# A change to a kernel

A Trainium2 kernel in raw Bass. Each change is traced through the code before it is run; then its result is given, and at the end why.

## The inputs

The reference program's inputs, by name, type and shape:

~~~text
x: float32 [64, 512, 512]
ctx_1024: float32 [64, 77, 512]
L0_xattn_Wq: float32 [512, 16, 32]
L0_xattn_Wk: float32 [512, 4, 32]
L0_xattn_Wv: float32 [512, 4, 32]
L0_xattn_Wo: float32 [32, 512]
L0_ffn_weight: float32 [512, 512]
L0_ffn_bias: float32 [512]
~~~

## The kernel

This version passes the check below. Parts that the changes do not touch are left out, as marked.

~~~python
from contextlib import ExitStack
import numpy as np
import concourse.bass as bass
from concourse import mybir
B, S, E = 64, 512, 512
CTX = 77
HEADS, GROUPS, D = 4, 4, 32
HD = HEADS * D
P = 128
EC = E // P
TPB = S // P
NP_ = B * TPB // 2
NT = B * TPB
SC = HEADS * CTX
VC = D + 2
HALF = P // 2
CHUNKS = 3
CR = -(-SC // CHUNKS)
STARTS = [min(c * CR, SC - P) for c in range(CHUNKS)]
CROWS = B * CTX
CT = CROWS // P
CLAST = CROWS - CT * P
XS = 4
UN = 2 * XS
GRP = NP_ // UN
SLOTS = 16
KEPT = SLOTS
RING = SLOTS // XS
ZEROED = 8
BR = 9
KFIRST = 8
CRING = 12
ORING = 8
WC = 2 * HD + HEADS
WQ_SUM, WQ_MEAN, WQ_CENTRE = 9, 14, 16
FW_SUM, FW_MEAN, FW_CUT, FW_TERN = 13, 19, 21, 22
BIAS_ROWS = 17
FW_T = FW_TERN + 4
KV_AHEAD = (14, 20)
X_AHEAD = (28, 32, 35, 38)
PROJ, ROPE, SCORE, VALUE, HEAD, RESID, STAT, RSTD = range(8)
BACK = RSTD - SCORE
EPS = 1e-5
MAGIC = float(12582912 + 0x6600)
HALF_OFFSET = 1536.0
ROPE_BASE = 10000.0
def segments():
    out = []
    for c, start in enumerate(STARTS):
        for h in range(HEADS):
            lo, hi = max(c * CR, CTX * h), min(c * CR + CR, SC, CTX * (h + 1))
            if lo < hi:
                assert c <= h <= c + 1
                out.append((c, lo - start, hi - lo, h, lo - CTX * h))
    return out
def build(nc, x, ctx_in, wq, wk, wv, wo, fw, fb, ident_d, qcos_d, qsin_d, kcos_d, ksin_d, out):
    F32, F32R = mybir.dt.float32, mybir.dt.float32r
    F16, BF16 = mybir.dt.float16, mybir.dt.bfloat16
    ALU, ACT, AX = mybir.AluOpType, mybir.ActivationFunctionType, mybir.AxisListType
    SEGS = segments()
    K_DMAS, V_DMAS = HEADS, len(SEGS)
# ... lines 62 to 65 left out
    with stack:
        def sb(name, shape, dt=F32):
            return stack.enter_context(nc.sbuf_tensor(name, shape, dt))
        def sem(name):
            return stack.enter_context(nc.semaphore(name))
        k_scr = nc.dram_tensor("k_scr", (P, CROWS), F32, kind="Internal").ap()
        v_scr = nc.dram_tensor("v_scr", (CROWS, HEADS, VC), F32, kind="Internal").ap()
        x_sb = sb("x_sb", [P, XS, TPB, E])
        with nc.sbuf_tensor("wkv_parts", [P, 2, EC, WC], F32R) as wkv_r, \
                nc.sbuf_tensor("cT_parts", [P, 2, 2, EC, P], F32R) as cT_parts:
            pass
        PARTS = 2 * EC * WC + 2 * 2 * EC * P
        x1_sb = sb("x1_sb", [P, SLOTS * TPB * E])
        xT_sb = sb("xT_sb", [P, 2, EC, P])
        q_sb = sb("q_sb", [P, 2 * HD])
# ... lines 81 to 85 left out
        pT_sb = sb("pT_sb", [P, 2, CHUNKS * P])
        pv_sb = sb("pv_sb", [P, 2, HEADS, VC])
        pw_sb = sb("pw_sb", [P, 2, HEADS, D + 1])
        pw2_sb = sb("pw2_sb", [P, 2, 2, D + 1])
        o_sb = sb("o_sb", [P, 2, D + 1])
# ... lines 91 to 95 left out
        bn_sb = sb("bn_sb", [P, 2, 2, 6])
        mv_sb = sb("mv_sb", [P, UN, 2, 3])
# ... lines 98 to 101 left out
        rinv_sb = sb("rinv_sb", [P, 2, HEADS])
# ... lines 103 to 105 left out
        mean1 = sb("mean1", [P, NT])
# ... lines 107 to 121 left out
        at = [PARTS]
        def early(*shape):
            n = int(np.prod(shape))
            v = x1_sb[:, at[0]:at[0] + n]
            at[0] += n
            names = "abcd"[:len(shape)]
            return v.rearrange(f"p ({' '.join(names)}) -> p {' '.join(names)}",
                               **{k: s for k, s in zip(names, shape)})
# ... lines 130 to 161 left out
        xT_ps, y_ps, sc_ps, pT_ps = (
            stack.enter_context(nc.psum_tensor(n, [P, 2, 512], F32)) for n in ("xT_ps", "y_ps", "sc_ps", "pT_ps"))
        bank = [ps[:, n, :] for ps in (xT_ps, y_ps, sc_ps, pT_ps) for n in range(2)]
        def rows_of(ps, at0, n):
            return ps[:, :, at0:at0 + n * HALF].rearrange("p h (c r) -> p c h r", c=n)
        def scores():
            return sc_ps[:, :, 0:SC].rearrange("p n (h a) -> p n h a", a=CTX)
        ident_in, ktable_in, krest_in, qtable_in = (
            sem(n) for n in ("ident_in", "ktable_in", "krest_in", "qtable_in"))
        wq_in, wkv_in, wo_in, wo_rest_in, fw_in, fb_in = (
            sem(n) for n in ("wq_in", "wkv_in", "wo_in", "wo_rest_in", "fw_in", "fb_in"))
        c_in = [sem(f"c_in{n}") for n in range(CRING)]
        k_out = [sem(f"k_out{n}") for n in range(ORING)]
        v_out = [sem(f"v_out{n}") for n in range(ORING)]
        x_in = [sem(f"x_in{n}") for n in range(UN)]
        k_in = [sem(f"k_in{n}") for n in range(2)]
        v_in = [sem(f"v_in{n}") for n in range(2)]
        x1_out = [sem(f"x1_out{n}") for n in range(XS)]
        x1_in = [sem(f"x1_in{n}") for n in range(XS)]
        y_out = [sem(f"y_out{n}") for n in range(XS)]
        zeroed = sem("zeroed")
        prep = sem("prep")
        wo_ready, fsum_ready, fsum_done, f_tern = (
            sem(n) for n in ("wo_ready", "fsum_ready", "fsum_done", "f_tern"))
        fT_done, fT_copied = sem("fT_done"), sem("fT_copied")
        cT_done, cT_copied, kv_done, kr_ready, v_copied, kT_done, kT_copied = (
            sem(n) for n in ("cT_done", "cT_copied", "kv_done", "kr_ready", "v_copied",
                             "kT_done", "kT_copied"))
        k_copied, k_mul = sem("k_copied"), sem("k_mul")
        whi_ready, wlo_ready, wvb_ready, clo_ready = (
            sem(n) for n in ("whi_ready", "wlo_ready", "wvb_ready", "clo_ready"))
        rs_ready = sem("rs_ready")
        xT_done, xT_copied_t, q_done, q_copied = (
            sem(n) for n in ("xT_done", "xT_copied_t", "q_done", "q_copied"))
        rope_mul, qr_ready, qT_done, qT_copied = (
            sem(n) for n in ("rope_mul", "qr_ready", "qT_done", "qT_copied"))
        sc_done, mx_ready, sub_done, exp_done_t = (
            sem(n) for n in ("sc_done", "mx_ready", "sub_done", "exp_done_t"))
        pT_done, pT_copied_t, pv_done, pv_copied = (
            sem(n) for n in ("pT_done", "pT_copied_t", "pv_done", "pv_copied"))
        rinv_ready, o_part, o_ready, os_ready, wq_mean, wq_centred = (
            sem(n) for n in ("rinv_ready", "o_part", "o_ready", "os_ready", "wq_mean", "wq_centred"))
        wq_summed = sem("wq_summed")
        oT_done, oT_copied, y_done, added_t, sq_done, amax_done = (
            sem(n) for n in ("oT_done", "oT_copied", "y_done", "added_t", "sq_done", "amax_done"))
        bn_step, mv_ready, mean_ready = sem("bn_step"), sem("mv_ready"), sem("mean_ready")
        mid, var_ready, scale_T, scale_row, scale_B, scale_ready, bias_ready = (
            sem(n) for n in ("mid", "var_ready", "scale_T", "scale_row", "scale_B",
                             "scale_ready", "bias_ready"))
        quant_01, quant_23, qT2_done, qT2_copied, ffn_half, ffn_done, mean_added, sum_done_t = (
            sem(n) for n in ("quant_01", "quant_23", "qT2_done", "qT2_copied", "ffn_half", "ffn_done", "mean_added", "sum_done_t"))
        def at_least(eng, s, n):
            if isinstance(n, int) and n <= 0:
                return
            eng.wait_ge(s, n)
        def steps(eng, step):
            for k in range(UN):
                step(k, k, 0)
            with eng.Fori(1, GRP) as g:
                for k in range(UN):
                    step(g * UN + k, k, g)
            for k in range(RSTD):
                step(NP_ + k, k, GRP)
        def stage(i, k, g, lag):
            if isinstance(i, int) and not 0 <= i - lag < NP_:
                return None
            return i - lag, (k - lag) % UN, g + (k - lag) // UN
        def x1_at(kj, gj, t=None):
            off = (gj % RING) * (UN * 2 * E) + kj * 2 * E
            if t is None:
                return x1_sb[:, bass.ds(off, 2 * E)]
            return x1_sb[:, bass.ds(off + t * E, E)]
        def x1_turn(g, k):
            return ((g + (B - KEPT) // XS) % RING) * (XS * TPB * E) + k * TPB * E
        def stat_of(a, j, t, back):
            return a[:, bass.ds((j - SLOTS if back else j + B - KEPT) * TPB + t, 1)]
        def rs2_of(j, t, back):
            return rs_flat[:, bass.ds(((j - SLOTS if back else j + B - KEPT) * TPB + t) * 2 + 4 * BACK + 1, 1)]
        def wv_cols(part):
            return wkv_r[:, part, :, HD:WC].rearrange("p c (h d) -> p c h d", h=HEADS)
        def wv_part(part):
            return wv_cols(part)[:, :, :, 0:D]
        def wv_mean(part):
            return wv_cols(part)[:, :, :, D]
        block = stack.enter_context(nc.Block())
        @block.sync
        def _(sp):
# ... lines 249 to 263 left out
            def x_load(b):
                for n in range(2):
                    sp.dma_start(x_sb[:, b, 2 * n:2 * n + 2, :], xv[b, :, 2 * n:2 * n + 2, :])\
                      .then_inc(x_in[2 * b + n], 16)
            def k_step(b, k):
                for h in range(HEADS):
                    sp.dma_start(k_blk[D * h:D * h + D, k % 2, CTX * h:CTX * h + CTX],
                                 k_scr[D * h:D * h + D, bass.ds(b * CTX, CTX)]).then_inc(k_in[k % 2], 16)
            def v_step(b, k, segs):
                for c, r, n, h, a in segs:
                    sp.dma_start(v_blk[r:r + n, k % 2, c, h, :], v_scr[bass.ds(b * CTX + a, n), h, :])\
                      .then_inc(v_in[k % 2], 16)
            def k_fetch(b, k):
                at_least(sp, sc_done, 2 * (b - 2) + 2)
                k_step(b, k)
            def v_fetch(b, k):
                at_least(sp, pv_done, 2 * (b - 2) + 2)
                v_step(b, k, SEGS)
# ... lines 282 to 284 left out
            for j in range(CT + 3):
# ... lines 286 to 305 left out
                elif j == 11:
                    sp.dma_start(fbias, fb.unsqueeze(0).broadcast_to([BR, E])).then_inc(fb_in, 16)
                    sp.dma_start(qcos[:, :, :], qcos_d).then_inc(qtable_in, 16)
                    sp.dma_start(qsin[:, :, :], qsin_d).then_inc(qtable_in, 16)
# ... lines 310 to 324 left out
            def batch_step(b, k, g, store=True):
                for n in range(2):
                    at_least(sp, added_t, 4 * (b - XS) + 2 * n + 2)
                    sp.dma_start(x_sb[:, k, 2 * n:2 * n + 2, :].rearrange("p t e -> p (t e)"),
                                 xv[bass.ds(b, 1), :, 2 * n:2 * n + 2, :].rearrange("b p t e -> p (b t e)"))\
                      .then_inc(x_in[2 * k + n], 16)
                if store:
                    store_x1(b - XS, k, g - 1)
            def store_x1(b, k, g):
                sp.dma_start(ov[bass.ds(b, 1)].rearrange("b p t e -> p (b t e)"),
                             x1_sb[:, bass.ds((g % RING) * (XS * TPB * E) + k * TPB * E, TPB * E)])\
                  .then_inc(x1_out[k], 16)
# ... lines 337 to 349 left out
            def result_out(g, k, b):
                sp.wait_ge(sum_done_t, (g * XS + k) * TPB + TPB)
                sp.dma_start(ov[bass.ds(b, 1)].rearrange("b p t e -> p (b t e)"),
                             x1_sb[:, bass.ds(x1_turn(g, k), TPB * E)]).then_inc(y_out[k], 16)
            def x1_back(g, k):
                sp.wait_ge(y_out[k], (g - RING) * 16 + 16)
                sp.dma_start(x1_sb[:, bass.ds(x1_turn(g, k), TPB * E)],
                             ov[bass.ds(g * XS + k - SLOTS, 1)].rearrange("b p t e -> p (b t e)"))\
                  .then_inc(x1_in[k], 16)
            for k in range(XS):
                sp.wait_ge(x1_out[k], 16 * RING + 16 * ((B - KEPT) // XS))
            LAG = 2
# ... lines 362 to 379 left out
        def _(pool):
# ... lines 381 to 389 left out
            def swapped(ap):
                return ap.rearrange("p (a b) -> p a b", b=2)[:, :, ::-1]
            def ctx_step(j, n, rows=P):
                pool.wait_ge(k_copied, j + 1)
                at_least(pool, kr_ready, j - 1)
                for table, dst in ((kcos, ka_sb), (ksin, kb_sb)):
                    row = table[0:rows, bass.ds(j, 1), :]
                    pool.tensor_tensor(dst[0:rows, n, :].rearrange("p (h d) -> p h d", h=HEADS),
                                       ks_sb[0:rows, n, :].rearrange("p (h d) -> p h d", h=HEADS),
                                       row.broadcast_to([rows, HEADS, D]), ALU.mult).then_inc(k_mul, 1)
                at_least(pool, kT_done, j - 1)
                pool.wait_ge(k_mul, 2 * j + 2)
                pool.tensor_tensor(kr_sb[0:rows, n, :].rearrange("p (a b) -> p a b", b=2),
                                   ka_sb[0:rows, n, :].rearrange("p (a b) -> p a b", b=2),
                                   swapped(kb_sb[0:rows, n, :]), ALU.add).then_inc(kr_ready, 1)
            pool.wait_ge(ktable_in, 32)
            for j in range(CT + 1):
                if j == KFIRST:
                    pool.wait_ge(krest_in, 32)
                ctx_step(j, j % 2, P if j < CT else CLAST)
            pool.wait_ge(qtable_in, 32)
            def step(i, k, g):
                proj, rope, score, value, head, resid, stat, rstd = (stage(i, k, g, lag) for lag in range(RSTD + 1))
                if rope:
                    j, kj, gj = rope
                    at_least(pool, qr_ready, j)
                    pool.wait_ge(q_copied, j + 1)
                    half = slice(2 * (kj % 2), 2 * (kj % 2) + 2)
                    def turned(table, dst):
                        pool.tensor_tensor(dst[:, :].rearrange("p (t h d) -> p t h d", t=2, h=HEADS),
                                           q_sb[:, :].rearrange("p (t h d) -> p t h d", t=2, h=HEADS),
                                           table[:, half, :].unsqueeze(2).broadcast_to([P, 2, HEADS, D]),
                                           ALU.mult).then_inc(rope_mul, 1)
                    turned(qcos, qa_sb)
                if score or rstd:
                    at = slice(0 if score else 1, 2 if rstd else 1)
                    js, ks = i - SCORE, (k - SCORE) % UN
                    if score:
                        pool.wait_ge(mv_ready, 2 * score[0] + 2)
                    if rstd:
                        pool.wait_ge(sq_done, 2 * rstd[0] + 2)
                    pool.tensor_tensor(ve_sb[:, k % 2, :, at], mv_sb[:, ks, :, 1:3][:, :, at], eps_sb[:, :, at],
                                       ALU.add).then_inc(var_ready, 1)
                if rope:
                    turned(qsin, qb_sb)
                if score or rstd:
                    pool.wait_ge(var_ready, js + 1)
                    pool.tensor_tensor(rs_sb[:, bass.ds(js, 1), :, at].rearrange("p a t n -> p (a t) n"),
                                       ve_sb[:, k % 2, :, at], mhalf[:, :, at], ALU.pow).then_inc(rs_ready, 1)
                if rope:
                    j, kj, gj = rope
                    at_least(pool, qT_done, j - 1)
                    pool.wait_ge(rope_mul, 2 * j + 2)
                    pool.tensor_tensor(qr_sb[:, kj % 2, :].rearrange("p (a b) -> p a b", b=2),
                                       qa_sb[:, :].rearrange("p (a b) -> p a b", b=2),
                                       swapped(qb_sb[:, :]), ALU.add).then_inc(qr_ready, 1)
                if head:
                    j, kj, gj = head
                    pool.wait_ge(rinv_ready, j + 1)
                    pool.tensor_tensor(pw_sb[:, :, :, :].rearrange("p t h d -> p (t h) d"),
                                       pv_sb[:, :, :, 0:D + 1].rearrange("p t h d -> p (t h) d"),
                                       rinv_sb[:, :, :].rearrange("p t h -> p (t h)").unsqueeze(2)
                                       .broadcast_to([P, 2 * HEADS, D + 1]), ALU.mult).then_inc(o_part, 1)
                if head:
                    j, kj, gj = head
                    pool.wait_ge(o_part, 2 * j + 1)
                    pool.tensor_tensor(pw2_sb[:, :, :, :], pw_sb[:, :, 0:2, :], pw_sb[:, :, 2:4, :],
                                       ALU.add).then_inc(o_part, 1)
                    at_least(pool, oT_done, j)
                    pool.wait_ge(o_part, 2 * j + 2)
                    pool.tensor_tensor(os_sb[:, :, 0, :], pw2_sb[:, :, 0, 0:D], pw2_sb[:, :, 1, 0:D],
                                       ALU.add).then_inc(o_ready, 1)
                    pool.tensor_tensor(o_sb[:, :, :], pw2_sb[:, :, 0, :], pw2_sb[:, :, 1, :],
                                       ALU.add).then_inc(o_ready, 1)
                    pool.wait_ge(o_ready, 2 * j + 2)
                    pool.tensor_tensor(os_sb[:, :, 1, :], o_sb[:, :, 0:D], os_sb[:, :, 0, :].bitcast(F32),
                                       ALU.subtract).then_inc(os_ready, 1)
                    pool.tensor_tensor(mean1[:, bass.ds(2 * j, 2)], o_sb[:, :, D], mv_sb[:, kj, :, 0],
                                       ALU.add).then_inc(mean_ready, 1)
            steps(pool, step)
        @block.scalar
        def _(act):
            act.dma_start(wo4[0:D, :], wo).then_inc(wo_in, 16)
            act.wait_ge(wkv_in, 32)
            act.activation(wkv_r[:, 0, :, 0:HD], wkv[:, :, 0, :], ACT.Copy).then_inc(whi_ready, 1)
            act.activation(wv_part(0), wv_raw, ACT.Copy).then_inc(whi_ready, 1)
            def ctx_step(j, m, rows=P):
                act.wait_ge(cT_done, j + 1)
                at_least(act, kv_done, j - 1)
                act.activation(cT_r[m][:, 0, :, 0:rows],
                               bank[m][:, :].rearrange("p (c r) -> p c r", c=EC)[:, :, 0:rows],
                               ACT.Copy).then_inc(cT_copied, 1)
            def ctx_late(j, rows=P):
                m, n = j % 2, j % ORING
                act.wait_ge(kv_done, j + 1)
                at_least(act, k_mul, 2 * (j - 1))
                act.activation(ks_sb[0:rows, m, :], bank[2 + m][0:rows, 0:HD], ACT.Copy).then_inc(k_copied, 1)
                at_least(act, v_out[n], 16 * (j // ORING))
                act.activation(v_sb[0:rows, n, :, 0:D + 1],
                               bank[2 + m][0:rows, HD:WC].rearrange("p (h d) -> p h d", h=HEADS),
                               ACT.Copy).then_inc(v_copied, 1)
            def keys_out(j, rows=P):
                m, n = j % 2, j % ORING
                act.wait_ge(kT_done, j + 1)
                at_least(act, k_out[n], 16 * (j // ORING))
                act.activation(kT_sb[:, n, 0:rows], bank[4 + m][:, 0:rows], ACT.Copy, scale=D ** -0.5)\
                   .then_inc(kT_copied, 1)
            ctx_step(0, 0)
            for j in range(CT + 3):
# ... lines 499 to 505 left out
                if (j - FW_T) % 3 == 0 and 0 <= o < EC:
                    act.wait_ge(fT_done, o + 1)
                    act.activation(wT[:, :, o * P:(o + 1) * P],
                                   bank[6 + o % 2][:, 0:E // 2].bitcast(F16).rearrange("p (c r) -> p c r", c=EC),
                                   ACT.Copy).then_inc(fT_copied, 1)
            def step(i, k, g):
                proj, rope, score, value, head, resid, stat, rstd = (stage(i, k, g, lag) for lag in range(RSTD + 1))
                def square(t):
                    j, kj, gj = stat
                    act.wait_ge(added_t, 2 * j + t + 1)
                    at_least(act, sq_done, 2 * j + t)
                    act.activation(sq_sb[:, :], x1_at(kj, gj, t), ACT.Square, scale=E ** -0.5,
                                   accum_out=mv_sb[:, (kj + BACK) % UN, t, 2:3]).then_inc(sq_done, 1)
                if head:
                    j, kj, gj = head
                    act.wait_ge(pv_done, j + 1)
                    at_least(act, o_part, 2 * j)
                    act.activation(pv_sb[:, :, :, :].rearrange("p t h d -> p (t h d)"),
                                   bank[6][:, 0:2 * HEADS * VC], ACT.Copy).then_inc(pv_copied, 1)
                if score:
                    j, kj, gj = score
                    act.wait_ge(qT_done, j + 1)
                    if resid:
                        act.wait_ge(oT_done, resid[0] + 1)
                    at_least(act, sc_done, j)
                    act.activation(qT_sb[:, :].rearrange("p (c h r) -> p c h r", c=2, h=2), rows_of(sc_ps, SC, 2),
                                   ACT.Copy).then_inc(qT_copied, 1)
                if resid:
                    j, kj, gj = resid
                    act.wait_ge(oT_done, j + 1)
                    at_least(act, y_done, j)
                    act.activation(oT_sb[:, :].rearrange("p (c h r) -> p c h r", c=1, h=2), rows_of(sc_ps, SC + P, 1),
                                   ACT.Copy).then_inc(oT_copied, 1)
                if proj:
                    j, kj, gj = proj
                    act.wait_ge(xT_done, j + 1)
                    at_least(act, q_done, j)
                    for t in range(2):
                        act.activation(xT_sb[:, t, :, :].rearrange("p c (h r) -> p c h r", h=2),
                                       rows_of(xT_ps, t * E // 2, EC), ACT.Copy).then_inc(xT_copied_t, 1)
                    if isinstance(j, int) and j == 0:
                        keys_out(CT, CLAST)
                if value:
                    j, kj, gj = value
                    act.wait_ge(pT_done, j + 1)
                    at_least(act, pv_done, j)
                    for t in range(2):
                        act.activation(pT_sb[:, t, :].rearrange("p (c h r) -> p c h r", c=CHUNKS, h=2),
                                       rows_of(pT_ps, t * CHUNKS * HALF, CHUNKS), ACT.Copy).then_inc(pT_copied_t, 1)
                if stat:
                    square(0)
                if score:
                    j, kj, gj = score
                    act.wait_ge(rs_ready, j + 1)
                    act.wait_ge(sub_done, j + 1)
                    for t in range(2):
                        act.activation(e_sb[:, kj % 2, t, :], e_sb[:, kj % 2, t, :], ACT.Exp,
                                       scale=rs_sb[:, bass.ds(j, 1), t, 0]).then_inc(exp_done_t, 1)
                if proj:
                    j, kj, gj = proj
                    act.wait_ge(q_done, j + 1)
                    at_least(act, rope_mul, 2 * j)
                    act.activation(q_sb[:, :], bank[0][:, 0:2 * HD], ACT.Copy).then_inc(q_copied, 1)
                if stat:
                    square(1)
            steps(act, step)
            act.wait_ge(scale_ready, 1)
            act.wait_ge(mean_ready, NP_)
            def quantise(g, k, back):
                j = g * XS + k
                if back:
                    act.wait_ge(x1_in[k], (g - RING) * 16 + 16)
                at_least(act, qT2_done, 2 * j - 1)
                for t in range(2):
                    act.activation(qm_sb[:, 0, t, :], x1_sb[:, bass.ds(x1_turn(g, k) + t * E, E)], ACT.Copy,
                                   bias=MAGIC, scale=rs2_of(j, t, back)).then_inc(quant_01, 1)
            def quantise_2(g, k, back):
                j = g * XS + k
                at_least(act, qT2_done, 2 * j)
                act.activation(qm_sb[:, 1, 0, :], x1_sb[:, bass.ds(x1_turn(g, k) + 2 * E, E)], ACT.Copy,
                               bias=MAGIC, scale=rs2_of(j, 2, back)).then_inc(quant_23, 1)
            def add_mean(g, k, ts, back):
                j = g * XS + k
                for t in ts:
                    at_least(act, sum_done_t, 4 * (j - 2) + t + 1)
                    act.activation(u_sb[:, k % 2, t, :], x1_sb[:, bass.ds(x1_turn(g, k) + t * E, E)], ACT.Identity,
                                   bias=stat_of(mean1, j, t, back)).then_inc(mean_added, 1)
            def turn(g, k, back):
                j = g * XS + k
                left = B - j if isinstance(j, int) else B
                mean_back = not isinstance(j, int) or j + 1 >= SLOTS
                if left > 2:
                    quantise(g + (k + 2) // XS, (k + 2) % XS, back)
                if left > 1:
                    add_mean(g + (k + 1) // XS, (k + 1) % XS, (0, 1), mean_back)
                if left > 2:
                    quantise_2(g + (k + 2) // XS, (k + 2) % XS, back)
                if left > 1:
                    add_mean(g + (k + 1) // XS, (k + 1) % XS, (2, 3), mean_back)
# ... lines 605 to 616 left out
        def _(dve):
            done = [0]
            def then(ins):
                done[0] += 1
                ins.then_inc(prep, 1)
                dve.wait_ge(prep, done[0])
            def low_ctx(j, m, rows=P):
                dve.wait_ge(cT_copied, j + 1)
                dve.tensor_tensor(cT_r[m][:, 1, :, 0:rows],
                                  bank[m][:, :].rearrange("p (c r) -> p c r", c=EC)[:, :, 0:rows],
                                  cT_r[m][:, 0, :, 0:rows].bitcast(F32), ALU.subtract).then_inc(clo_ready, 1)
# ... lines 628 to 630 left out
            dve.wait_ge(ident_in, 16)
            dve.tensor_scalar(wo_t[0:D, 0:D], ident[0:D, 0:D], wo_m[0:D, 0:1], None, ALU.mult).then_inc(wo_ready, 1)
            dve.wait_ge(fsum_done, 1)
            then(dve.tensor_copy(wbar[:, :], bank[6][:, 0:D]))
# ... lines 635 to 654 left out
            for j in range(CT + 3):
# ... lines 656 to 662 left out
                elif j == WQ_SUM + 2:
                    dve.tensor_tensor(wq_sum, wq_sum, wq_groups[3], ALU.add).then_inc(wq_summed, 1)
                if FW_SUM <= j < FW_SUM + EC:
                    c = j - FW_SUM
# ... lines 667 to 669 left out
                    if c == EC - 1:
                        dve.tensor_reduce(cols[:, 0:1], fsum4, AX.X, ALU.add).then_inc(fsum_ready, 1)
                if j == WQ_CENTRE:
                    dve.wait_ge(wq_mean, 1)
# ... lines 674 to 691 left out
                elif j == BIAS_ROWS + 3:
                    then(dve.tensor_tensor(fbias, fbias, bpart16, ALU.subtract))
                    then(dve.scalar_tensor_tensor(out=brow[0:BR, :], in0=fbias, scalar=rcol[:, 5:6],
                                                  in1=brow[0:BR, :], op0=ALU.mult, op1=ALU.add))
                if j == FW_CUT:
                    dve.wait_ge(fsum_done, 2)
                    then(dve.tensor_scalar(cols[:, 1:2], bank[6][:, HD:HD + 1], 1.0 / (E * E), None, ALU.mult))
                    dve.tensor_scalar(cols[:, 2:3], cols[:, 1:2], 0.5, None, ALU.mult).then_inc(prep, 1)
                    done[0] += 1
                    then(dve.tensor_scalar(cols[:, 3:4], cols[:, 1:2], -0.5, None, ALU.mult))
                    then(dve.tensor_copy(ident16[:, :], ident[:, :]))
                o, part = (j - FW_TERN) // 3, (j - FW_TERN) % 3
                if 0 <= o < EC:
                    if part == 0:
                        then(dve.tensor_scalar(fpos[:, o, :], fw_sb[:, o, :], cols[:, 2:3], None, ALU.is_gt))
                    elif part == 1:
                        then(dve.tensor_scalar(fneg[:, o, :], fw_sb[:, o, :], cols[:, 3:4], None, ALU.is_lt))
                    else:
                        dve.tensor_tensor(w16[:, o, :], fpos[:, o, :], fneg[:, o, :], ALU.subtract).then_inc(f_tern, 1)
            def step(i, k, g):
                proj, rope, score, value, head, resid, stat, rstd = (stage(i, k, g, lag) for lag in range(RSTD + 1))
                if head:
                    j, kj, gj = head
                    dve.wait_ge(pv_copied, j + 1)
                    dve.reciprocal(rinv_sb[:, :, :], pv_sb[:, :, :, D + 1]).then_inc(rinv_ready, 1)
                if score:
                    j, kj, gj = score
                    at_least(dve, pT_done, j - 1)
                    if rope:
                        dve.wait_ge(bn_step, 2 * rope[0] + 2)
                    dve.wait_ge(sc_done, j + 1)
                    dve.tensor_reduce(mx_sb[:, :, :, :].rearrange("p n t h -> p n (t h)"), scores(),
                                      AX.X, ALU.max).then_inc(mx_ready, 1)
                if rope:
                    j, kj, gj = rope
                    if not score:
                        dve.wait_ge(bn_step, 2 * j + 2)
                    for t in range(2):
                        dve.bn_aggr(mv_sb[:, kj, t, 0:2], bn_sb[:, kj % 2, t, :]).then_inc(mv_ready, 1)
                if score:
                    j, kj, gj = score
                    dve.wait_ge(mx_ready, j + 1)
                    dve.tensor_tensor(e_sb[:, kj % 2, :, :].rearrange("p t (n h a) -> p n t h a", n=2, a=CTX),
                                      scores().rearrange("p n (t h) a -> p n t h a", t=2),
                                      mx_sb[:, :, :, :].unsqueeze(4).broadcast_to([P, 2, 2, HEADS // 2, CTX]),
                                      ALU.subtract).then_inc(sub_done, 1)
                if proj:
                    j, kj, gj = proj
                    dve.wait_ge(x_in[kj], gj * 16 + 16)
                    dve.bn_stats(bn_sb[:, kj % 2, 0, :], x_sb[:, kj // 2, 2 * (kj % 2), :]).then_inc(bn_step, 1)
                if resid:
                    j, kj, gj = resid
                    if kj % 2 == 0:
                        dve.wait_ge(x1_out[kj // 2], gj * 16 + 16)
                    for t in range(2):
                        dve.wait_ge(y_done, j + 1)
                        dve.scalar_tensor_tensor(out=x1_at(kj, gj, t), in0=x_sb[:, kj // 2, 2 * (kj % 2) + t, :],
                                                 scalar=mv_sb[:, kj, t, 0:1], in1=y_ps[:, t, :],
                                                 op0=ALU.subtract, op1=ALU.add).then_inc(added_t, 1)
                if stat:
                    j, kj, gj = stat
                    dve.wait_ge(added_t, 2 * j + 2)
                    dve.tensor_reduce(amax[:, bass.ds(2 * j, 2)],
                                      x1_at(kj, gj).rearrange("p (t e) -> p t e", t=2), AX.X, ALU.max,
                                      apply_absolute_value=True).then_inc(amax_done, 1)
                if proj:
                    j, kj, gj = proj
                    dve.bn_stats(bn_sb[:, kj % 2, 1, :], x_sb[:, kj // 2, 2 * (kj % 2) + 1, :]).then_inc(bn_step, 1)
            steps(dve, step)
            done[0] = 0
            def mids(ins):
                done[0] += 1
                ins.then_inc(mid, 1)
                dve.wait_ge(mid, done[0])
            dve.wait_ge(amax_done, NP_)
            dve.wait_ge(rs_ready, NP_ + BACK)
            rs2_all = rs_sb[:, BACK:NP_ + BACK, :, 1]
            mids(dve.tensor_tensor(st_a.rearrange("p (a t) -> p a t", t=2),
                                   amax[:, :].rearrange("p (a t) -> p a t", t=2), rs2_all, ALU.mult))
            dve.tensor_reduce(cols[:, 2:3], st_a, AX.X, ALU.max).then_inc(scale_T, 1)
            dve.wait_ge(scale_row, 1)
            dve.tensor_reduce(row_sb[0:1, 0:1], bank[0][0:1, 0:P], AX.X, ALU.max).then_inc(scale_B, 1)
            dve.wait_ge(scale_row, 2)
            mids(dve.tensor_scalar(cols[:, 4:5], bank[1][:, 0:1], 1.0 / 127.0, None, ALU.mult))
            dve.tensor_tensor(cols[:, 6:7], cols[:, 1:2], cols[:, 4:5], ALU.mult).then_inc(mid, 1)
            done[0] += 1
            mids(dve.reciprocal(cols[:, 5:6], cols[:, 4:5]))
            dve.tensor_scalar(cols[:, 6:7], cols[:, 6:7], 1e-30, None, ALU.max).then_inc(mid, 1)
            done[0] += 1
            dve.tensor_scalar(rs2_all, rs2_all, cols[:, 5:6], None, ALU.mult).then_inc(scale_ready, 1)
            dve.wait_ge(mid, done[0])
            a, a1, a2, part, row = (cols[0:BR, 3:4], rcol[:, 6:7], rcol[:, 7:8], a16[:, :], rcol[:, 3:4])
# ... lines 784 to 794 left out
            dve.tensor_copy(brow[HALF:HALF + BR, :], brow[0:BR, :])
            dve.tensor_copy(bones[HALF:HALF + BR, :], bones[0:BR, :]).then_inc(bias_ready, 1)
            def unoffset(j, m, par):
                dve.wait_ge(qT2_done, 2 * j + m + 1)
                ps = (xT_ps, y_ps)[m]
                dve.tensor_scalar(q16T_sb[:, 4 * par + 2 * m:4 * par + 2 * m + 2, :, :].rearrange("p t c (n r) -> p (t c) n r", n=2),
                                  ps[:, :, 0:E // 2].bitcast(F16).rearrange("p n (b r) -> p b n r", r=HALF),
                                  -HALF_OFFSET, None, ALU.add).then_inc(qT2_copied, 1)
            def add(g, k, t):
                j = g * XS + k
                dve.wait_ge(mean_added, 4 * j + t + 1)
                if t % 2 == 0:
                    dve.wait_ge(ffn_done, 2 * j + t // 2 + 1)
                dve.scalar_tensor_tensor(out=x1_sb[:, bass.ds(x1_turn(g, k) + t * E, E)], in0=bank[4 + t][:, :],
                                         scalar=cols[:, 6:7], in1=u_sb[:, k % 2, t, :], op0=ALU.mult,
                                         op1=ALU.add).then_inc(sum_done_t, 1)
            def quantise(g, k, back):
                j = g * XS + k
                if back:
                    dve.wait_ge(x1_in[k], (g - RING) * 16 + 16)
                at_least(dve, qT2_done, 2 * j)
                dve.tensor_scalar(qm_sb[:, 1, 1, :], x1_sb[:, bass.ds(x1_turn(g, k) + 3 * E, E)],
                                  rs2_of(j, 3, back), MAGIC, ALU.mult, ALU.add).then_inc(quant_23, 1)
            def turn(g, k, back):
                j = g * XS + k
                left = B - j if isinstance(j, int) else B
                for m in range(2):
                    if left > 1:
                        unoffset(j + 1, m, (k + 1) % 2)
                    if m == 1 and left > 2:
                        quantise(g + (k + 2) // XS, (k + 2) % XS, back)
                    for t in range(2):
                        add(g, k, 2 * m + t)
# ... lines 828 to 839 left out
        def _(pe):
            pe.wait_ge(ident_in, 16)
            def ctx_T(j, rows=P):
                n = j % CRING
                pe.wait_ge(c_in[n], j // CRING * 16 + 16)
                at_least(pe, clo_ready, j - 1)
                for c in range(EC):
                    last = pe.transpose(bank[j % 2][:, c * P:c * P + rows],
                                        ctx_sb[0:rows, n, c * P:(c + 1) * P], ident[0:rows, 0:rows])
                last.then_inc(cT_done, 1)
            def ctx_kv(j, n, rows=P):
                m = n % 2
                at_least(pe, v_copied, j - 1)
                pe.wait_ge(clo_ready, j + 1)
                for n, (a, b) in enumerate(((0, 1), (1, 0), (0, 0))):
                    for c in range(EC):
                        last = pe.matmul(bank[2 + m][0:rows, 0:WC], cT_r[m][:, a, c, 0:rows], wkv_r[:, b, c, :],
                                         start=n == 0 and c == 0, stop=n == 2 and c == EC - 1)
                last.then_inc(kv_done, 1)
            def ctx_kT(j, n, rows=P):
                m = n % 2
                pe.wait_ge(kr_ready, j + 1)
                at_least(pe, kT_copied, j - 1)
                pe.transpose(bank[4 + m][:, 0:rows], kr_sb[0:rows, m, :], ident[0:rows, 0:rows])\
                  .then_inc(kT_done, 1)
# ... lines 865 to 905 left out
            def held(done_by, n, count, more):
                if isinstance(n, int):
                    pe.wait_ge(done_by, n)
                else:
                    pe.wait_ge(done_by, count)
                    pe.reg_add(count, count, more)
            def halves(ps, at0, src):
                for n in range(2):
                    lo, hi = n * HALF, (n + 1) * HALF
                    last = pe.transpose(ps[0:src.shape[1], n, at0:at0 + HALF], src[lo:hi, :], ident[lo:hi, lo:hi])
                return last
            def step(i, k, g):
                proj, rope, score, value, head, resid, stat, rstd = (stage(i, k, g, lag) for lag in range(RSTD + 1))
                if proj:
                    pe.wait_ge(x_in[proj[1]], proj[2] * 16 + 16)
                if score or resid:
                    at_least(pe, sub_done, min(i - SCORE, NP_) if isinstance(i, int) else i - SCORE)
# ... lines 923 to 933 left out
                if proj:
# ... lines 935 to 937 left out
                    for t in range(2):
                        for c in range(EC):
                            last = halves(xT_ps, (t * EC + c) * HALF,
                                          x_sb[:, kj // 2, 2 * (kj % 2) + t, c * P:(c + 1) * P])
                    last.then_inc(xT_done, 1)
                    if isinstance(j, int) and j == 0:
                        ctx_kT(CT, CT % 4, CLAST)
                if value:
# ... lines 946 to 948 left out
                    for t in range(2):
                        for c, start in enumerate(STARTS):
                            last = halves(pT_ps, (t * CHUNKS + c) * HALF, e_sb[:, kj % 2, t, start:start + P])
                    last.then_inc(pT_done, 1)
                if score:
                    j, kj, gj = score
                    slot = kj // 2 % 2
                    if kj % 2 == 0:
# ... lines 957 to 960 left out
                    for t in range(2):
                        for n in range(2):
                            lo, hi, w = n * HALF, (n + 1) * HALF, SC // 2
                            last = pe.matmul(sc_ps[:, n, t * w:(t + 1) * w], qT_sb[lo:hi, t * P:(t + 1) * P],
                                             k_blk[lo:hi, slot, n * w:(n + 1) * w], start=True, stop=True)
                    last.then_inc(sc_done, 1)
                if resid:
                    j, kj, gj = resid
                    at_least(pe, added_t, 2 * j)
                    pe.wait_ge(oT_copied, j + 1)
                    for w in range(2):
                        for t in range(2):
                            rows = slice(t * HALF, (t + 1) * HALF)
                            last = pe.matmul(y_ps[:, t, :], oT_sb[rows, :], wst[rows, w, :], start=w == 0, stop=w == 1)
                    last.then_inc(y_done, 1)
                if proj:
                    j, kj, gj = proj
                    pe.wait_ge(xT_copied_t, 2 * j + 2)
                    for t in range(2):
                        for c in range(EC):
                            last = pe.matmul(bank[0][:, t * HD:(t + 1) * HD], xT_sb[:, t, c, :], wqs[:, c, :],
                                             start=c == 0, stop=c == EC - 1)
                    last.then_inc(q_done, 1)
                if value:
                    j, kj, gj = value
                    slot = kj // 2 % 2
                    if kj % 2 == 0:
                        pe.wait_ge(v_in[slot], gj * (2 * V_DMAS * 16) + (kj // 4 + 1) * (V_DMAS * 16))
                    pe.wait_ge(pT_copied_t, 2 * j + 2)
                    for t in range(2):
                        for c in (0, 2, 1):
                            at0 = (t * HEADS + c) * VC
                            last = pe.matmul(bank[6][:, at0:at0 + 2 * VC], pT_sb[:, t, c * P:(c + 1) * P],
                                             v_blk[:, slot, c, c:c + 2, :].rearrange("p h d -> p (h d)"),
                                             start=c == 0, stop=c == 1)
                    last.then_inc(pv_done, 1)
            steps(pe, step)
            pe.wait_ge(scale_T, 1)
            pe.matmul(bank[0][0:1, 0:P], cols[:, 2:3], ident[:, :], start=True, stop=True).then_inc(scale_row, 1)
            pe.wait_ge(scale_B, 1)
            pe.matmul(bank[1][:, 0:1], ones_sb[0:1, :], row_sb[0:1, 0:1], start=True, stop=True)\
              .then_inc(scale_row, 1)
            q01_count, q23_count = pe.alloc_register("q01_count"), pe.alloc_register("q23_count")
            pe.reg_mov(q01_count, 6)
            pe.reg_mov(q23_count, 6)
            def q_T(j, m):
                at_least(pe, qT2_copied, 2 * j + m - 1)
                held(quant_23 if m else quant_01, 2 * j + 2, q23_count if m else q01_count, 2)
                for t in range(2):
                    for c in range(EC):
                        for n in range(2):
                            lo, hi, at0 = n * HALF, (n + 1) * HALF, (t * EC + c) * HALF // 2
                            q16 = qm_sb[lo:hi, m, t, c * P:(c + 1) * P].bitcast(F16)
                            last = pe.transpose(bank[2 * m + n][:, at0:at0 + HALF // 2].bitcast(F16), q16[:, ::2],
                                                ident16[lo:hi, lo:hi])
                last.then_inc(qT2_done, 1)
# ... lines 1017 to 1037 left out
            def batch(j, par, more=True):
                for m in range(2):
                    ffn(j, par, m, 0)
                    if more:
                        q_T(j + 1, m)
                    ffn(j, par, m, 1)
# ... lines 1044 to 1048 left out
def kernel(**inputs):
# ... lines 1050 to 1054 left out
    def tables(pos):
        ang = pos.astype(f)[..., None] * inv
        c, s = np.cos(ang), np.sin(ang)
        return (np.ascontiguousarray(np.repeat(c, 2, axis=-1), f),
                np.ascontiguousarray(np.stack([s, -s], axis=-1).reshape(*pos.shape, D), f))
# ... lines 1060 to 1076 left out
    aps = [nc.dram_tensor(n, a.shape, mybir.dt.from_np(a.dtype), kind="ExternalInput").ap()
           for n, a in arrays.items()]
    out = nc.dram_tensor("out_y", (B, S, E), mybir.dt.float32, kind="ExternalOutput").ap()
# ... lines 1080 to 1083 left out
~~~

## The check

Each version is built for the chip and then run in the instruction-level simulator with its race detector on. The run must end, and the outputs must be finite and agree with the reference within bounds. A version can fail by a data race, a semaphore race, a deadlock, NaN or inf, wrong values, a read of memory that it has not written, or a refusal by the build. The simulator fills memory that was never written with NaN and refuses most reads of bytes that still belong to an earlier tile.

## Change 1, to the kernel above

~~~diff
--- before.py
+++ after.py
@@ -191,14 +191,14 @@
         whi_ready, wlo_ready, wvb_ready, clo_ready = (
             sem(n) for n in ("whi_ready", "wlo_ready", "wvb_ready", "clo_ready"))
         rs_ready = sem("rs_ready")
-        xT_done, xT_copied_t, q_done, q_copied = (
-            sem(n) for n in ("xT_done", "xT_copied_t", "q_done", "q_copied"))
+        xT_done, xT_copied, q_done, q_copied = (
+            sem(n) for n in ("xT_done", "xT_copied", "q_done", "q_copied"))
         rope_mul, qr_ready, qT_done, qT_copied = (
             sem(n) for n in ("rope_mul", "qr_ready", "qT_done", "qT_copied"))
         sc_done, mx_ready, sub_done, exp_done_t = (
             sem(n) for n in ("sc_done", "mx_ready", "sub_done", "exp_done_t"))
-        pT_done, pT_copied_t, pv_done, pv_copied = (
-            sem(n) for n in ("pT_done", "pT_copied_t", "pv_done", "pv_copied"))
+        pT_done, pT_copied, pv_done, pv_copied = (
+            sem(n) for n in ("pT_done", "pT_copied", "pv_done", "pv_copied"))
         rinv_ready, o_part, o_ready, os_ready, wq_mean, wq_centred = (
             sem(n) for n in ("rinv_ready", "o_part", "o_ready", "os_ready", "wq_mean", "wq_centred"))
         wq_summed = sem("wq_summed")
@@ -410,20 +410,21 @@
             pool.wait_ge(qtable_in, 32)
             def step(i, k, g):
                 proj, rope, score, value, head, resid, stat, rstd = (stage(i, k, g, lag) for lag in range(RSTD + 1))
+                js, ks = i - SCORE, (k - SCORE) % UN
+                at = slice(0 if score else 1, 2 if rstd else 1)
+                both = score or rstd
+                def turned(table, dst):
+                    half = slice(2 * (rope[1] % 2), 2 * (rope[1] % 2) + 2)
+                    pool.tensor_tensor(dst[:, :].rearrange("p (t h d) -> p t h d", t=2, h=HEADS),
+                                       q_sb[:, :].rearrange("p (t h d) -> p t h d", t=2, h=HEADS),
+                                       table[:, half, :].unsqueeze(2).broadcast_to([P, 2, HEADS, D]),
+                                       ALU.mult).then_inc(rope_mul, 1)
                 if rope:
                     j, kj, gj = rope
                     at_least(pool, qr_ready, j)
                     pool.wait_ge(q_copied, j + 1)
-                    half = slice(2 * (kj % 2), 2 * (kj % 2) + 2)
-                    def turned(table, dst):
-                        pool.tensor_tensor(dst[:, :].rearrange("p (t h d) -> p t h d", t=2, h=HEADS),
-                                           q_sb[:, :].rearrange("p (t h d) -> p t h d", t=2, h=HEADS),
-                                           table[:, half, :].unsqueeze(2).broadcast_to([P, 2, HEADS, D]),
-                                           ALU.mult).then_inc(rope_mul, 1)
                     turned(qcos, qa_sb)
-                if score or rstd:
-                    at = slice(0 if score else 1, 2 if rstd else 1)
-                    js, ks = i - SCORE, (k - SCORE) % UN
+                if both:
                     if score:
                         pool.wait_ge(mv_ready, 2 * score[0] + 2)
                     if rstd:
@@ -432,10 +433,17 @@
                                        ALU.add).then_inc(var_ready, 1)
                 if rope:
                     turned(qsin, qb_sb)
-                if score or rstd:
+                if both:
                     pool.wait_ge(var_ready, js + 1)
                     pool.tensor_tensor(rs_sb[:, bass.ds(js, 1), :, at].rearrange("p a t n -> p (a t) n"),
                                        ve_sb[:, k % 2, :, at], mhalf[:, :, at], ALU.pow).then_inc(rs_ready, 1)
+                if head:
+                    j, kj, gj = head
+                    pool.wait_ge(rinv_ready, j + 1)
+                    pool.tensor_tensor(pw_sb[:, :, :, :].rearrange("p t h d -> p (t h) d"),
+                                       pv_sb[:, :, :, 0:D + 1].rearrange("p t h d -> p (t h) d"),
+                                       rinv_sb[:, :, :].rearrange("p t h -> p (t h)").unsqueeze(2)
+                                       .broadcast_to([P, 2 * HEADS, D + 1]), ALU.mult).then_inc(o_part, 1)
                 if rope:
                     j, kj, gj = rope
                     at_least(pool, qT_done, j - 1)
@@ -445,27 +453,21 @@
                                        swapped(qb_sb[:, :]), ALU.add).then_inc(qr_ready, 1)
                 if head:
                     j, kj, gj = head
-                    pool.wait_ge(rinv_ready, j + 1)
-                    pool.tensor_tensor(pw_sb[:, :, :, :].rearrange("p t h d -> p (t h) d"),
-                                       pv_sb[:, :, :, 0:D + 1].rearrange("p t h d -> p (t h) d"),
-                                       rinv_sb[:, :, :].rearrange("p t h -> p (t h)").unsqueeze(2)
-                                       .broadcast_to([P, 2 * HEADS, D + 1]), ALU.mult).then_inc(o_part, 1)
-                if head:
-                    j, kj, gj = head
                     pool.wait_ge(o_part, 2 * j + 1)
                     pool.tensor_tensor(pw2_sb[:, :, :, :], pw_sb[:, :, 0:2, :], pw_sb[:, :, 2:4, :],
                                        ALU.add).then_inc(o_part, 1)
                     at_least(pool, oT_done, j)
                     pool.wait_ge(o_part, 2 * j + 2)
+                    pool.tensor_tensor(o_sb[:, :, :], pw2_sb[:, :, 0, :], pw2_sb[:, :, 1, :],
+                                       ALU.add).then_inc(o_ready, 1)
                     pool.tensor_tensor(os_sb[:, :, 0, :], pw2_sb[:, :, 0, 0:D], pw2_sb[:, :, 1, 0:D],
                                        ALU.add).then_inc(o_ready, 1)
-                    pool.tensor_tensor(o_sb[:, :, :], pw2_sb[:, :, 0, :], pw2_sb[:, :, 1, :],
-                                       ALU.add).then_inc(o_ready, 1)
+                    pool.wait_ge(o_ready, 2 * j + 1)
+                    pool.tensor_tensor(mean1[:, bass.ds(2 * j, 2)], o_sb[:, :, D], mv_sb[:, kj, :, 0],
+                                       ALU.add).then_inc(mean_ready, 1)
                     pool.wait_ge(o_ready, 2 * j + 2)
                     pool.tensor_tensor(os_sb[:, :, 1, :], o_sb[:, :, 0:D], os_sb[:, :, 0, :].bitcast(F32),
                                        ALU.subtract).then_inc(os_ready, 1)
-                    pool.tensor_tensor(mean1[:, bass.ds(2 * j, 2)], o_sb[:, :, D], mv_sb[:, kj, :, 0],
-                                       ALU.add).then_inc(mean_ready, 1)
             steps(pool, step)
         @block.scalar
         def _(act):
@@ -540,20 +542,20 @@
                     j, kj, gj = proj
                     act.wait_ge(xT_done, j + 1)
                     at_least(act, q_done, j)
-                    for t in range(2):
-                        act.activation(xT_sb[:, t, :, :].rearrange("p c (h r) -> p c h r", h=2),
-                                       rows_of(xT_ps, t * E // 2, EC), ACT.Copy).then_inc(xT_copied_t, 1)
+                    act.activation(xT_sb[:, :, :, :].rearrange("p t c (h r) -> p (t c) h r", h=2),
+                                   rows_of(xT_ps, 0, 2 * EC), ACT.Copy).then_inc(xT_copied, 1)
                     if isinstance(j, int) and j == 0:
                         keys_out(CT, CLAST)
+                if stat:
+                    square(0)
                 if value:
                     j, kj, gj = value
                     act.wait_ge(pT_done, j + 1)
                     at_least(act, pv_done, j)
-                    for t in range(2):
-                        act.activation(pT_sb[:, t, :].rearrange("p (c h r) -> p c h r", c=CHUNKS, h=2),
-                                       rows_of(pT_ps, t * CHUNKS * HALF, CHUNKS), ACT.Copy).then_inc(pT_copied_t, 1)
+                    act.activation(pT_sb[:, :, :].rearrange("p t (c h r) -> p (t c) h r", c=CHUNKS, h=2),
+                                   rows_of(pT_ps, 0, 2 * CHUNKS), ACT.Copy).then_inc(pT_copied, 1)
                 if stat:
-                    square(0)
+                    square(1)
                 if score:
                     j, kj, gj = score
                     act.wait_ge(rs_ready, j + 1)
@@ -566,8 +568,6 @@
                     act.wait_ge(q_done, j + 1)
                     at_least(act, rope_mul, 2 * j)
                     act.activation(q_sb[:, :], bank[0][:, 0:2 * HD], ACT.Copy).then_inc(q_copied, 1)
-                if stat:
-                    square(1)
             steps(act, step)
             act.wait_ge(scale_ready, 1)
             act.wait_ge(mean_ready, NP_)
@@ -714,6 +714,9 @@
                     j, kj, gj = head
                     dve.wait_ge(pv_copied, j + 1)
                     dve.reciprocal(rinv_sb[:, :, :], pv_sb[:, :, :, D + 1]).then_inc(rinv_ready, 1)
+                if rope:
+                    j, kj, gj = rope
+                    dve.bn_stats(bn_sb[:, kj % 2, 1, :], x_sb[:, kj // 2, 2 * (kj % 2) + 1, :]).then_inc(bn_step, 1)
                 if score:
                     j, kj, gj = score
                     at_least(dve, pT_done, j - 1)
@@ -754,9 +757,6 @@
                     dve.tensor_reduce(amax[:, bass.ds(2 * j, 2)],
                                       x1_at(kj, gj).rearrange("p (t e) -> p t e", t=2), AX.X, ALU.max,
                                       apply_absolute_value=True).then_inc(amax_done, 1)
-                if proj:
-                    j, kj, gj = proj
-                    dve.bn_stats(bn_sb[:, kj % 2, 1, :], x_sb[:, kj // 2, 2 * (kj % 2) + 1, :]).then_inc(bn_step, 1)
             steps(dve, step)
             done[0] = 0
             def mids(ins):
@@ -975,7 +975,7 @@
                     last.then_inc(y_done, 1)
                 if proj:
                     j, kj, gj = proj
-                    pe.wait_ge(xT_copied_t, 2 * j + 2)
+                    pe.wait_ge(xT_copied, j + 1)
                     for t in range(2):
                         for c in range(EC):
                             last = pe.matmul(bank[0][:, t * HD:(t + 1) * HD], xT_sb[:, t, c, :], wqs[:, c, :],
@@ -986,7 +986,7 @@
                     slot = kj // 2 % 2
                     if kj % 2 == 0:
                         pe.wait_ge(v_in[slot], gj * (2 * V_DMAS * 16) + (kj // 4 + 1) * (V_DMAS * 16))
-                    pe.wait_ge(pT_copied_t, 2 * j + 2)
+                    pe.wait_ge(pT_copied, j + 1)
                     for t in range(2):
                         for c in (0, 2, 1):
                             at0 = (t * HEADS + c) * VC
~~~

### Trace

1. Hunks in order.
 - Semaphore names: `xT_copied_t` becomes `xT_copied`, and `pT_copied_t` becomes `pT_copied`.
 - Pool `step`, top: `js, ks, at, both, turned` are computed outside their `if`s; `half` is computed inside `turned`.
 - Pool: the `pw_sb` product (waits `rinv_ready`, increments `o_part`) moves ahead of the `qr_sb` add.
 - Pool: `o_sb` is issued before `os_sb[:, :, 0]`. `mean1` moves ahead of the subtraction, behind `o_ready >= 2*j + 1`.
 - ACT: the two xT copies become one and the two pT copies become one. `square(0)` precedes the pT copy and `square(1)` precedes the exps.
 - DVE: the second `bn_stats` moves from `proj` at the end of a step to `rope` near the start of the next.
 - PE: the waits become `xT_copied, j + 1` and `pT_copied, j + 1`.

2. Hoisted Pool values. At i=0 both `score` and `rstd` are None, so `at = slice(1, 1)` and `js = -2`, but every use sits under `if both:`. In the Fori body `js` is the same expression as before. `turned` reads `rope[1]` only when called, and both calls are under `if rope:`. At i=128 `rope` is (127, 7, ...), so half = 2:4, as `kj % 2 = 1` gave before. No operand changes.

3. Can the earlier `rinv_ready` wait close a cycle with `qr_ready`? At step i, head is pair i-4. `rinv_ready` i-3 comes from DVE's first instruction of step i, behind `pv_copied` i-3, which is ACT's first work of step i, behind `pv_done` i-3, which ends PE step i-1. The late add at Pool step i is for pair i-1. ACT waits for that pair's `qT_done` in its score block at step i+1. PE step i-1 reaches pairs i-1 (proj), i-3 (score), i-4 (value) and i-6 (resid). DVE step i-1 needs `sc_done` and `y_done` from that same PE step. The end of ACT step i-1 needs `rs_ready` i-2, `q_done` i and `rope_mul` 2(i-1), all made by step i-1 work. None needs pair i-1 rotated. For i=4: `rinv_ready` 1 needs `pv_done` 1 from PE step 3, while Pool holds back pair 3, first used in scores at step 5. The chain runs backward only. PE's exact qT and oT waits are in left-out lines.

4. `pw_sb` and its neighbours. The product still increments `o_part` to 2j+1, then pw2 waits 2j+1 and increments to 2j+2. ACT's `at_least(act, o_part, 2 * j)` still protects `pv_sb` before rewriting it. Rotation touches `qa_sb`, `qb_sb` and `qr_sb`, none shared with head. The `rs_ready` write still precedes the new wait, so the exp's supply is not held.

5. Does `o_ready >= 2*j + 1` name the right producer? Before head j the count is 2j. The `o_sb` add is issued first and the `os_sb` add second, both on Pool. The Trainium skill's GPSIMD reference has each core go through instructions in turn and an instruction complete only when all eight cores are done. The second cannot be complete while a core still owes the first. Thus the first increment belongs to `o_sb`, which is exactly what `mean1` reads. Each core reads its own 16 partitions here. The count 2j+1 cannot be met by a different pair: the previous pair ended at 2j behind a wait for 2j. With the old issue order this wait would have named `os_sb`; the swap makes it match.

6. The subtraction still waits 2j+2, covering `o_sb` and `os_sb[:, :, 0]`. `os_sb` is still guarded by `at_least(pool, oT_done, j)`. `o_sb` of pair j overwrites bytes read by `mean1` and the subtraction of j-1. Both readers precede `os_ready` j, and `mean1` is now the earlier one. `mean1` reads `mv_sb[:, kj, :, 0]`; that slot is rewritten by `bn_aggr` of pair j+8 at step j+9, as before. `mean_ready` still ends at 128 = NP_.

7. The xT copy. Destination "p t c (h r) -> p (t c) h r": strides are t 512, c 128, so (t c) merges to 8 steps of 128. The result is [128, 8, 2, 64]. Source `rows_of(xT_ps, 0, 8)` takes columns 0:512 of both banks as [128, 8, 2, 64]. PE wrote `(t * EC + c) * HALF`, so block 5 (t=1, c=1) is at column 320 and lands in `xT_sb[:, 1, 1, :]`. There are three free dims, as before, and 1024 elements against the ScalarE page's 4K for PSUM. Reads spanned both banks before too.

8. The pT copy. t stride is 384 and c stride is 128, merging to 6 steps, giving [128, 6, 2, 64]. The source is columns 0:384 of banks 6 and 7, and PE wrote `(t * CHUNKS + c) * HALF`; block 4 is column 256, t=1 c=1. The values match.

9. Counts. One increment per pair, waited as j+1: pair 0 waits 1, pair 8 (g=1, k=0) waits 9, pair 127 waits 128. PE's matmuls into bank 0 and bank 6 wait for the whole copy, so no ACT read of those banks overlaps them. The next transposes follow those waits in PE's own stream. `at_least(act, q_done, j)` and `at_least(act, pv_done, j)` still precede the overwrites of `xT_sb` and `pT_sb`. No printed line keeps an old name.

10. Do the earlier squares block ACT? At step i, stat is pair i-6; `added_t` 2(i-6)+2 comes from DVE resid at step i-1. That needs `y_done` i-5 from PE step i-1, fed by `oT_copied` from ACT step i-1. Nothing from ACT step i is needed. For i=6: `added_t` 1 and 2 come from DVE step 5. `square(1)` waits `sq_done` 2j+1, so `sq_sb` writes remain serial. The target slot (i-6+5)%8 = (i-1)%8 is read by Pool at step i+1 with ks = (i-1)%8 after `sq_done` 2(i-6)+2. Its previous read was at Pool step i-7, and ACT has since passed `rs_ready` waits beyond it.

11. The moved `bn_stats`. Step 0: half 0 gives `bn_step` 1. Step 1: half 1 of pair 0 gives 2, the wait `bn_step` 2 holds, aggr runs, then pair 1 half 0 gives 3. Step 8: half 1 of pair 7 (kj=7, slot 1) gives 16, wait 16. Tail i=128: pair 127 gives 256, wait 256. The wait stands between producer and `bn_aggr` in both branches: `if rope: dve.wait_ge(bn_step, ...)` under score, and `if not score` at i=1. `bn_sb` slot kj%2 is next written at step j+2, after the aggr at j+1.

12. Is `x_sb` still there at step j+1? The reload of a pair waits `added_t` through that pair's resid at step j+5, later in DVE's own stream. Data arrival was waited by `x_in[kj]` at step j, and that semaphore covers both t of the pair. The bytes are valid.

13. Weighing. No buffer is new and no access is wider than its producer covers. The riskiest new access is `mean1` reading `o_sb` after only one of two increments; it is closed by `pool.wait_ge(o_ready, 2 * j + 1)` with `o_sb` now issued first. The remaining uncertainty is in PE lines that are left out (partly left out: step), which might use `o_ready` or an old name. The printed lines forecast a pass.

Verdict before the run: it passes the check (chance of passing: 90 in 100).

### Result

The version passed the check. It also gave the right result on a Trainium2 chip.

## Why change 1 passed

A near version failed with a data race:

~~~text
PsumBankConflict: PSUM bank conflict (core 0): PE WRITE(xT_ps) and the earlier Activation READ(xT_ps) both use PSUM bank 0, partitions 0-31, and nothing orders them: the earlier instruction is Activation instruction #164 and engine PE is only synchronized with Activation instructions through #163.
Prior Instruction I-2541 : ACT Activation out=[dt.float32@xT_sb_set+512:[[1024, 128], [1, 512]]] in=[dt.float32@xT_ps_set+256:[[1024, 128], [64, 4], [512, 2], [1, 64]], 0, 1, 0] func=ActivationFunctionType.Copy  update:S[xT_copied_t]++1
[cut]
~~~

From that version to this one (the hunks that bear on the fault; 3 others are left out):

~~~diff
--- before.py
+++ after.py
@@ -543,7 +543,6 @@
                     act.wait_ge(xT_done, j + 1)
                     at_least(act, q_done, j)
-                    for t in range(2):
-                        act.activation(xT_sb[:, t, :, :].rearrange("p c (h r) -> p c h r", h=2),
-                                       rows_of(xT_ps, t * E // 2, EC), ACT.Copy).then_inc(xT_copied_t, 1)
+                    act.activation(xT_sb[:, :, :, :].rearrange("p t c (h r) -> p (t c) h r", h=2),
+                                   rows_of(xT_ps, 0, 2 * EC), ACT.Copy).then_inc(xT_copied, 1)
                     if isinstance(j, int) and j == 0:
                         keys_out(CT, CLAST)
@@ -978,6 +976,6 @@
                 if proj:
                     j, kj, gj = proj
+                    pe.wait_ge(xT_copied, j + 1)
                     for t in range(2):
-                        pe.wait_ge(xT_copied_t, 2 * j + t + 1)
                         for c in range(EC):
                             last = pe.matmul(bank[0][:, t * HD:(t + 1) * HD], xT_sb[:, t, c, :], wqs[:, c, :],
~~~

The easiest place to break is PE's projection matmul. It writes `bank[0][:, t * HD:(t + 1) * HD]`, and `bank[0]` is `xT_ps[:, 0, :]`. ACT's xT copies read that bank for both values of `t`. PE may therefore write only after the whole of `xT_ps` has been copied out, even though the t = 0 matmuls need only half of `xT_sb`.

The near version waited inside the loop with `pe.wait_ge(xT_copied_t, 2 * j + t + 1)`. At t = 0 the count 2j+1 proves only the first copy. The message names the second copy as Activation instruction #164: its input `xT_ps_set+256` equals `t * E // 2` at t = 1, and `[512, 2]` reaches both banks. PE was synchronized only through #163. The PE write is likely a t = 0 matmul. Its columns 0 to 127 are disjoint from the 256 to 511 being read, but the bank is the same.

The rule comes from the message, and the Trainium skill's PSUM page agrees: guard by bank and quadrant, not by address. Here one ACT instruction reads columns 0 to 511 of both banks, and `pe.wait_ge(xT_copied, j + 1)` stands before the t loop, so its count proves all reads complete. The kernel before the change was protected by `pe.wait_ge(xT_copied_t, 2 * j + 2)`, also before the loop.

The trace in hindsight. Step 9 decided it: both matmul groups wait for a whole copy before writing bank 0 or bank 6. Steps 7 and 8 support it, with block 5 at column 320 and block 4 at column 256 both landing on t = 1, c = 1. Step 13 named `mean1` as the riskiest access, which step 5 had closed soundly. The near version's run points to the bank 0 wait instead.

The guards before PE's next transposes, and the exact qT and oT waits in step 3, rest on left-out PE lines. The simulator pass settles that no race or deadlock was found there and that no unseen line keeps an old semaphore name. The separate chip run gave the right result.

To carry over. When a PSUM evacuation is split or merged, check that a matmul reusing one of its banks waits for every copy that reads that bank in a quadrant the matmul writes, not just for the copy supplying its operand, even where the columns are disjoint.
